# Reordered PE, ACT and DVE steps in the attention loop, and a separate staging buffer with earlier loads for the expert weights

A Trainium2 kernel in raw Bass, reviewed for correctness before it was run.

## The reference

~~~python
import numpy as np
import jax
import jax.numpy as jnp
def _softmax(x, axis=-1):
    return jax.nn.softmax(x, axis=axis)
def _gelu(x):
    return jax.nn.gelu(x, approximate=True)
def _silu(x):
    return jax.nn.silu(x)
def _sigmoid(x):
    return jax.nn.sigmoid(x)
def _layernorm(x, axis=-1, eps=1e-05):
    m = jnp.mean(x, axis=axis, keepdims=True)
    v = jnp.var(x, axis=axis, keepdims=True)
    return (x - m) / jnp.sqrt(v + eps)
def _scatter_add(tgt, idx, src, axis=0):
    return tgt.at[idx].add(src)
def _segment_sum(src, seg, n):
    return jax.ops.segment_sum(src, seg, n)
kernel_name = 'mk_adaln_d1_jaxref_r8_563a82'
def setup_inputs(seed: int=0):
    np.random.seed(seed)
    _w = jnp.asarray
    def _L0_attn_setup():
        import jax, jax.numpy as jnp
        import numpy as np
        D_HEAD = 64
        MASK_FILL = -1000000.0
        key = jax.random.key(seed)
        ks = jax.random.split(key, 5)
        batch, seq, d_model, n_heads, d_head = (4, 256, 128, 16, D_HEAD)
        bound_qkv = float(np.sqrt(6.0 / (d_model + n_heads * d_head)))
        bound_out = float(np.sqrt(6.0 / (d_head + n_heads * d_model)))
        return {'resid': jax.random.normal(ks[0], (batch, seq, d_model), dtype=jnp.float32), 'W_Q': jax.random.uniform(ks[1], (d_model, n_heads, d_head), jnp.float32, -bound_qkv, bound_qkv), 'W_K': jax.random.uniform(ks[2], (d_model, n_heads, d_head), jnp.float32, -bound_qkv, bound_qkv), 'W_V': jax.random.uniform(ks[3], (d_model, n_heads, d_head), jnp.float32, -bound_qkv, bound_qkv), 'W_out': jax.random.uniform(ks[4], (d_head, n_heads, d_model), jnp.float32, -bound_out, bound_out), 'b_out': jnp.zeros((d_model,), dtype=jnp.float32)}
    _L0_attn_in = _L0_attn_setup()
    def _L0_ffn_setup():
        import jax, jax.numpy as jnp
        import numpy as np
        from jax import lax
        D = 128
        H = 512
        E = 8
        TOPK = 2
        key = jax.random.key(seed)
        ks = jax.random.split(key, 7)
        s = 0.02
        return {'x': jax.random.normal(ks[0], (2, 256, D), dtype=jnp.float32), 'W1': jax.random.normal(ks[1], (E, D, H), dtype=jnp.float32) * s, 'b1': jnp.zeros((E, H), dtype=jnp.float32), 'W2': jax.random.normal(ks[2], (E, H, D), dtype=jnp.float32) * s, 'b2': jnp.zeros((E, D), dtype=jnp.float32), 'Wr': jax.random.normal(ks[3], (D, E), dtype=jnp.float32) * s, 'br': jnp.zeros((E,), dtype=jnp.float32)}
    _L0_ffn_in = _L0_ffn_setup()
    _L0_c = _w((lambda *s: np.random.randn(*s).astype(np.float32) * 0.05)(16, 128))
    _L0_wmod = _w((lambda *s: np.random.randn(*s).astype(np.float32) * 0.05)(128, 6 * 128) * 128 ** (-0.5))
    _d = {'L0_attn_resid': _L0_attn_in['resid'], 'L0_attn_W_Q': _L0_attn_in['W_Q'], 'L0_attn_W_K': _L0_attn_in['W_K'], 'L0_attn_W_V': _L0_attn_in['W_V'], 'L0_attn_W_out': _L0_attn_in['W_out'], 'L0_attn_b_out': _L0_attn_in['b_out'], 'L0_ffn_W1': _L0_ffn_in['W1'], 'L0_ffn_b1': _L0_ffn_in['b1'], 'L0_ffn_W2': _L0_ffn_in['W2'], 'L0_ffn_b2': _L0_ffn_in['b2'], 'L0_ffn_Wr': _L0_ffn_in['Wr'], 'L0_ffn_br': _L0_ffn_in['br'], 'L0_c': _L0_c, 'L0_wmod': _L0_wmod}
    _x0 = _d['L0_attn_resid']
    _d['L0_attn_resid'] = jax.random.normal(jax.random.fold_in(jax.random.key(seed), 1), (16, 512, 128), dtype=_x0.dtype)
    del _x0
    return _d
def reference(L0_attn_resid, L0_attn_W_Q, L0_attn_W_K, L0_attn_W_V, L0_attn_W_out, L0_attn_b_out, L0_ffn_W1, L0_ffn_b1, L0_ffn_W2, L0_ffn_b2, L0_ffn_Wr, L0_ffn_br, L0_c, L0_wmod):
    def _L0_attn_ref(resid, W_Q, W_K, W_V, W_out, b_out):
        import jax, jax.numpy as jnp
        import numpy as np
        D_HEAD = 64
        MASK_FILL = -1000000.0
        seq = resid.shape[1]
        d_head = W_Q.shape[-1]
        q = jnp.einsum('bsd,dhk->bshk', resid, W_Q)
        k = jnp.einsum('bsd,dhk->bshk', resid, W_K)
        v = jnp.einsum('bsd,dhk->bshk', resid, W_V)
        scores = jnp.einsum('bqhk,bkhd->bhqd', q, k.astype(q.dtype)) if False else jnp.einsum('bqhc,bshc->bhqs', q, k)
        scores = scores / jnp.sqrt(jnp.asarray(d_head, dtype=scores.dtype))
        causal_mask = jnp.triu(jnp.ones((seq, seq), dtype=bool), k=1)
        scores = jnp.where(causal_mask, MASK_FILL, scores)
        probs = jax.nn.softmax(scores, axis=-1)
        z = jnp.einsum('bhqs,bshc->bqhc', probs, v)
        out = jnp.einsum('bqhc,chd->bqd', z, W_out) + b_out
        return out
    def _L0_ffn_ref(x, W1, b1, W2, b2, Wr, br):
        import jax, jax.numpy as jnp
        import numpy as np
        from jax import lax
        D = 128
        H = 512
        E = 8
        TOPK = 2
        B, S, _ = x.shape
        xf = x.reshape(-1, D)
        logits = xf @ Wr + br
        topv, _ = lax.top_k(logits, TOPK)
        thresh = topv[:, TOPK - 1:TOPK]
        masked = jnp.where(logits >= thresh, logits, -jnp.inf)
        weights = jax.nn.softmax(masked, axis=-1)
        h = jax.nn.gelu(jnp.einsum('td,edh->eth', xf, W1) + b1[:, None, :], approximate=False)
        expert_out = jnp.einsum('eth,ehd->etd', h, W2) + b2[:, None, :]
        out = jnp.einsum('etd,te->td', expert_out, weights)
        return out.reshape(B, S, D)
    x = L0_attn_resid
    mod = (_silu(L0_c) @ L0_wmod).reshape(L0_c.shape[0], 6, 1, -1)
    sa, ca, ga, sb, cb, gb = (mod[:, 0], mod[:, 1], mod[:, 2], mod[:, 3], mod[:, 4], mod[:, 5])
    ga = (2 * (ga >= 0) - 1) * jnp.maximum(jnp.abs(ga), 0.25)
    gb = (2 * (gb >= 0) - 1) * jnp.maximum(jnp.abs(gb), 0.25)
    h = _layernorm(x, axis=-1) * (1 + ca) + sa
    x = x + ga * _L0_attn_ref(h, L0_attn_W_Q, L0_attn_W_K, L0_attn_W_V, L0_attn_W_out, L0_attn_b_out)
    h = _layernorm(x, axis=-1) * (1 + cb) + sb
    x = x + gb * _L0_ffn_ref(h, L0_ffn_W1, L0_ffn_b1, L0_ffn_W2, L0_ffn_b2, L0_ffn_Wr, L0_ffn_br)
    return x
_drawn_inputs = setup_inputs
def setup_inputs(seed=0):
    import zlib
    import numpy as np
    out = dict(_drawn_inputs(seed))
    spreads = {'L0_attn_b_out': (0.0, 0.338),
     'L0_ffn_b1': (0.0, 0.8),
     'L0_ffn_b2': (0.0, 0.487),
     'L0_ffn_br': (0.0, 0.46)}
    factors = {'L0_attn_W_Q': 8.0,
     'L0_attn_W_K': 8.0,
     'L0_attn_W_V': 4.134,
     'L0_attn_W_out': 4.081,
     'L0_ffn_W1': 5.97,
     'L0_ffn_W2': 5.39,
     'L0_ffn_Wr': 3.655}
    for name, (base, spread) in spreads.items():
        noise = np.random.default_rng([zlib.crc32(name.encode()), seed]).standard_normal(out[name].shape)
        drawn = base * np.exp(spread * noise) if base else spread * noise
        out[name] = jnp.asarray(drawn.astype(out[name].dtype))
    for name, factor in factors.items():
        out[name] = (out[name] * factor).astype(out[name].dtype)
    return out
~~~

## The kernel before

This version passed the check below.

Parts that the change does not touch are left out, as marked.

~~~python
from contextlib import ExitStack
import concourse.bass as bass
from concourse import mybir
F32 = mybir.dt.float32
F32R = mybir.dt.float32r
ALU = mybir.AluOpType
ACT = mybir.ActivationFunctionType
AX = mybir.AxisListType
ds = bass.ds
P = 128
EPS = 1e-5
NEG = -1e30
BIG = 3e38
GATE_MIN = 0.25
ROW_ORDER = [3, 2, 0, 1]
UNITS = [[3], [2, 0], [1]]
UNIT_END = [1, 3, 4]
ROW_AT = {3: 0, 2: 512, 0: 896, 1: 1024}
ROW_IN_BANK = {3: 0, 2: 0, 0: 384, 1: 0}
HEAD_COLS = 1280
V_CHUNKS = [[0, 1], [2, 3], [4], [5, 6], [7], [], [], []]
KEY_AT = {0: 0, 1: 512, 3: 896, 2: 1024}
def adaln_moe_kernel(nc, resid, W_Q, W_K, W_V, W_out, b_out, W1, b1, W2, b2, Wr, br, c_in, wmod, out):
    B, S, D = resid.shape
    NH, DH = W_Q.shape[1], W_Q.shape[2]
    E, _, H = W1.shape
    NT = S // P
    NP = NH // 2
    HC = H // P
    QK = NH * DH
    SCALE = float(DH) ** -0.5
    assert D == P and S == 512 and DH == 64 and NP == 8 and E == 8 and HC == 4 and B >= 3
    with ExitStack() as ctx:
        def sb(name, shape, dt=F32, at=ctx):
            return at.enter_context(nc.sbuf_tensor(name, shape, dt))
        def sem(name):
            return ctx.enter_context(nc.semaphore(name))
        banks = ctx.enter_context(nc.psum_tensor("banks", [P, 8, 512], F32))
# ... lines 39 to 76 left out
        with ExitStack() as pa:
# ... lines 78 to 100 left out
            with ExitStack() as ps:
# ... lines 102 to 130 left out
                with nc.Block() as block:
                    @block.sync
                    def _(sp):
                        sp.dma_start(x_all[:, 0:NT, :], resid[0].rearrange("(t p) d -> p t d", p=P)).then_inc(x_in, 16)
                        sp.dma_start(c_rows, c_in).then_inc(load_rows, 16)
                        sp.dma_start(b1_rows, b1.rearrange("e (c p) -> (e c) p", p=P)).then_inc(load_rows, 16)
                        sp.dma_start(wmod_sb, wmod).then_inc(load_mod, 16)
                        for dst, src, load in zip(raw_w, (W_Q, W_K, W_V), load_w):
                            sp.dma_start(dst, src.rearrange("d h c -> d (h c)")).then_inc(load, 16)
                    @block.gpsimd
                    def _(pool):
# ... lines 142 to 155 left out
                        for half in range(2):
                            pool.dma_start(raw_wo[half * DH:(half + 1) * DH, :].rearrange("p (n d) -> p n d", n=NP),
                                           wo_v[half]).then_inc(load_w[3], 16)
                        pool.wait_ge(load_kept, 64)
                    @block.tensor
                    def _(pe):
                        pe.wait_ge(pool_const, 3)
                        pe.wait_ge(load_rows, 32)
                        pe.transpose(g_bank[:, 0:B], c_rows, ident[0:B, 0:B])
                        pe.transpose(g_bank[:, B:B + E * HC], b1_rows, ident[0:E * HC, 0:E * HC]).then_inc(cols_ps, 1)
                        pe.wait_ge(silu_ok, 1)
                        pe.wait_ge(load_mod, 16)
# ... lines 168 to 172 left out
                    def _(act):
                        act.wait_ge(cols_ok, 2)
                        act.activation(e_c, c_cols, ACT.Exp, scale=-1.0).then_inc(exp_c, 1)
                        for (hi, lo), raw, load, n in zip(flat_w, raw_w + [raw_wo], load_w, (1, 1, 1, 2)):
                            act.wait_ge(load, 16 * n)
                            act.activation(hi, raw, ACT.Copy).then_inc(w_rounded, 1)
                    @block.vector
                    def _(dve):
# ... lines 181 to 186 left out
                        dve.tensor_copy(c_cols, g_bank[:, 0:B]).then_inc(cols_ok, 1)
                        dve.tensor_copy(b1_cols[:, :], g_bank[:, B:B + E * HC]).then_inc(cols_ok, 1)
                        dve.wait_ge(exp_c, 1)
                        link(dve.tensor_scalar(e1_c, e_c, 1.0, None, ALU.add))
# ... lines 191 to 238 left out
            with nc.Block() as block:
                @block.sync
                def _(sp):
                    def dup(b, p):
                        sp.wait_ge(k_hi, pair(1, b, p) + 1)
                        for h in range(2):
                            own = slice(h * DH, (h + 1) * DH)
# ... lines 246 to 248 left out
                    def body(b, first, last):
                        if first:
                            dup(0, 0)
                        for p in range(NP):
                            if p == 0 and not last:
                                sp.wait_ge(x_in, 16 * b + 16)
                                sp.dma_start(x_all[:, ds((b + 1) * NT, NT), :],
                                             resid[ds(b + 1, 1)].rearrange("b (t p) d -> p (b t) d", p=P))\
# ... lines 257 to 283 left out
                def _(pe):
# ... lines 285 to 300 left out
                    def h_transposes(b):
# ... lines 302 to 304 left out
                        mm.then_inc(lnT_ps, 1)
                    def scores(b, p, h, u, begin):
                        if h == 0 and u == 0:
                            pe.wait_ge(q_lo, pair(2, b, p) + 2)
# ... lines 309 to 321 left out
                    T_UNITS = [[(0, 0, r, r * P) for r in range(4)],
# ... lines 323 to 346 left out
                    def weigh_values(b, p):
# ... lines 348 to 358 left out
                        mm.then_inc(z_ps, 1)
                    def values(b, p, n, i):
                        t, half = i % 4, i // 4
                        if n == 0:
# ... lines 363 to 368 left out
                        split_product((q_bank, k_bank)[n], (h_hi[:, toks], h_lo[:, toks]),
                                      (wv[0][:, cols], wv[1][:, cols])).then_inc(v_ps, 1)
                    def project_out(b, part, k_taken):
                        if part == 0:
                            pe.wait_ge(z_done, pair(1, b, NP))
# ... lines 374 to 387 left out
                    def body(b, first, last):
# ... lines 389 to 391 left out
                        for p in range(NP):
                            begin = first and p == 0
                            prev, prev2 = before(b, p), two_before(b, p)
                            scores(b, p, 0, 0, begin)
                            if not (last and p == NP - 1):
                                if p > 0 and V_CHUNKS[p - 1]:
                                    banks_free = (v_done, 8 * b + V_CHUNKS[p - 1][-1] + 1)
                                elif p == 6 and not last:
                                    banks_free = (h_full, b + 2)
                                else:
                                    banks_free = None
                                k_free = {3: (o_gated, b), 5: (x_mid, b)}.get(p) if not first else None
                                project(*after(b, p), banks_free, k_free)
                            scores(b, p, 0, 1, begin)
                            scores(b, p, 0, 2, begin)
                            if not (first and p < 2):
                                weigh_values(*prev2)
                            out_parts = list(range(NT)) if p == 2 and not first else []
                            if not begin:
                                transposes(*prev, 0, first and p == 1)
                                transposes(*prev, 1, first and p == 1)
                            scores(b, p, 1, 0, begin)
                            for n, i in enumerate(V_CHUNKS[p]):
                                values(b, p, n, i)
                            if not begin:
                                transposes(*prev, 2, False)
                            if p == 4 and not first:
                                attention_T(b - 1, pair(1, b, p) + 2)
                            if p == 5 and not last:
                                pe.wait_ge(q_lo, pair(2, b, p) + 4)
                                h_transposes(b + 1)
                            if out_parts:
                                project_out(b - 1, out_parts.pop(0), pair(1, b, p) + 2)
                            scores(b, p, 1, 1, begin)
                            if not begin:
                                transposes(*prev, 3, False)
                            if out_parts:
                                project_out(b - 1, out_parts.pop(0), pair(1, b, p) + 2)
                            scores(b, p, 1, 2, begin)
                            if not begin:
                                transposes(*prev, 4, False)
                            for part in out_parts:
                                project_out(b - 1, part, None)
                    end = B - 1
                    batches(pe, body)
                    weigh_values(end, NP - 2)
                    for u in range(5):
                        transposes(end, NP - 1, u, False)
                    weigh_values(end, NP - 1)
                    for part in range(NT):
                        project_out(end, part, pair(1, end, NP))
                    attention_T(end, None)
                @block.scalar
                def _(act):
                    def h_evac(b):
                        act.wait_ge(lnT_ps, b + 1)
                        if not isinstance(b, int) or b > 0:
# ... lines 449 to 451 left out
                    def round_qk(b, p, reused):
# ... lines 453 to 455 left out
                        for h in range(2):
                            half = slice(h * DH, (h + 1) * DH)
                            act.activation(q_split[half, p % 2, h, :], q_bank[half, :], ACT.Copy).then_inc(q_hi, 1)
                        act.wait_ge(qk_ps, pair(2, b, p) + 2)
                        act.activation(k_own[:, p % 2, :], k_bank, ACT.Copy).then_inc(k_hi, 1)
                    def evac_T(b, p, u, begin):
                        act.wait_ge(t_ps, pair(5, b, p) + u + 1)
# ... lines 463 to 474 left out
                    def round_h(b):
                        act.wait_ge(h_full, b + 1)
                        if not isinstance(b, int) or b > 0:
                            act.wait_ge(qk_ps, pair(2, b, 0))
                        act.activation(h_hi[:, :], hf[:, :], ACT.Copy).then_inc(h_rounded, 1)
                    def round_z(b, p):
                        act.wait_ge(z_ps, pair(1, b, p) + 1)
                        if p == 0 and (not isinstance(b, int) or b > 0):
                            act.wait_ge(o_ps, b)
                        act.activation(z_hi[:, p, :], g_bank, ACT.Copy).then_inc(z_rounded, 1)
                    h_evac(0)
                    round_h(0)
                    round_qk(0, 0, False)
                    def body(b, first, last):
                        for p in range(NP):
                            begin = first and p == 0
                            prev = before(b, p)
                            if not (last and p == NP - 1):
                                round_qk(*after(b, p), not begin)
                            exponentials(b, p, 0, ROW_ORDER)
                            if not begin:
                                evac_T(*prev, 1, first and p == 1)
                            if not (first and p < 2) and p != 2:
                                round_z(*two_before(b, p))
                            exponentials(b, p, 1, [3])
                            for n, i in enumerate(V_CHUNKS[p]):
                                act.wait_ge(v_ps, 8 * b + i + 1)
                                act.activation(v_sb[:, i % 4, (i // 4) * 512:(i // 4) * 512 + 512],
                                               (q_bank, k_bank)[n], ACT.Copy).then_inc(v_done, 1)
                            if p == 5 and not last:
                                h_evac(b + 1)
                            if p == 6 and not last:
                                round_h(b + 1)
                            exponentials(b, p, 1, [2, 0])
                            if not begin:
                                evac_T(*prev, 3, False)
                            exponentials(b, p, 1, [1])
                            if p == 2:
                                round_z(*two_before(b, p))
                    batches(act, body)
                    round_z(B - 1, NP - 2)
                    evac_T(B - 1, NP - 1, 1, False)
                    evac_T(B - 1, NP - 1, 3, False)
                    round_z(B - 1, NP - 1)
                @block.vector
                def _(dve):
                    def ln_stats(b):
                        dve.wait_ge(x_in, 16 * b + 16)
                        for t in range(NT):
                            dve.bn_stats(stats[:, t, :], x_all[:, ds(b * NT + t, 1), :].rearrange("p a d -> p (a d)"))\
                                .then_inc(ln_stat, 1)
                        for t in range(NT):
                            wait_alone(dve, ln_stat, NT * b + t + 1)
                            dve.bn_aggr(meanvar[:, t, :], stats[:, t, :]).then_inc(ln_mv, 1)
                    def ln_apply(b):
# ... lines 530 to 532 left out
                        for t in range(NT):
                            dve.tensor_scalar(xn[:, t, :], x_all[:, ds(b * NT + t, 1), :].rearrange("p a d -> p (a d)"),
                                              meanvar[:, t, 0:1], rstd[:, t:t + 1], ALU.subtract, ALU.mult)\
                                .then_inc(ln_xn, 1)
                    def rest_h(b):
                        dve.wait_ge(h_rounded, b + 1)
                        dve.tensor_tensor(h_lo[:, :], hf[:, :], h_hi[:, :].bitcast(F32), ALU.subtract).then_inc(h_rest, 1)
                    def rest_q(b, p, h):
                        own, other = slice(h * DH, (h + 1) * DH), slice((1 - h) * DH, (2 - h) * DH)
                        dve.wait_ge(q_hi, pair(2, b, p) + h + 1)
                        dve.tensor_tensor(q_split[other, p % 2, h, :], q_bank[own, :],
                                          q_split[own, p % 2, h, :].bitcast(F32), ALU.subtract).then_inc(q_lo, 1)
                    def rest_k(b, p):
                        dve.wait_ge(k_hi, pair(1, b, p) + 1)
                        dve.tensor_tensor(k_rest[:, p % 2, :], k_bank, k_own[:, p % 2, :].bitcast(F32),
                                          ALU.subtract).then_inc(k_lo, 1)
                    def evac_T(b, p, u, begin):
                        dve.wait_ge(t_ps, pair(5, b, p) + u + 1)
# ... lines 551 to 557 left out
                        dve.tensor_copy(dst, src).then_inc(t_dve, 1)
                    def mask_and_max(b, p, h, u, early):
                        if h == 0 and u == 0 and not early:
                            wait_alone(dve, t_ps, pair(5, b, p) - 5)
# ... lines 562 to 594 left out
                    def body(b, first, last):
                        for p in range(NP):
                            begin = first and p == 0
                            early = first and p < 2
                            prev = before(b, p)
                            has_next = not (last and p == NP - 1)
                            if p == 3 and not first:
# ... lines 602 to 604 left out
                            if not begin:
                                invert_sums(*prev, 1)
                            mask_and_max(b, p, 0, 0, early)
                            if has_next:
                                rest_q(*after(b, p), 0)
                            mask_and_max(b, p, 0, 1, early)
                            if has_next:
                                rest_q(*after(b, p), 1)
                            mask_and_max(b, p, 0, 2, early)
                            if not begin:
                                evac_T(*prev, 0, first and p == 1)
                            if has_next:
                                rest_k(*after(b, p))
                            mask_and_max(b, p, 1, 0, early)
                            invert_sums(b, p, 0)
                            if not begin:
                                evac_T(*prev, 2, False)
                            if p == 6 and not last:
                                rest_h(b + 1)
                            mask_and_max(b, p, 1, 1, early)
                            mask_and_max(b, p, 1, 2, early)
                            if not begin:
                                evac_T(*prev, 4, False)
                            if p == 4 and not first:
                                add_attention(b - 1)
                            if p == 2 and not last:
                                ln_stats(b + 1)
                            if p == 3 and not last:
                                ln_apply(b + 1)
                    batches(dve, body)
                    end = B - 1
                    rest_z(end, NP - 3)
                    invert_sums(end, NP - 1, 1)
                    rest_z(end, NP - 2)
                    for u in (0, 2, 4):
                        evac_T(end, NP - 1, u, False)
                    rest_z(end, NP - 1)
                    gate_attention(end)
                    add_attention(end)
        with ExitStack() as pb:
            def sbb(name, shape, dt=F32):
                return sb(name, shape, dt, pb)
            h2_hi = sbb("h2_hi", [P, S], F32R)
            h2_lo = sbb("h2_lo", [P, S], F32R)
            w1_hi = sbb("w1_hi", [P, E, H], F32R)
            w1_lo = sbb("w1_lo", [P, E, H], F32R)
            w2_hi = sbb("w2_hi", [P, E, HC, D], F32R)
            w2_lo = sbb("w2_lo", [P, E, HC, D], F32R)
            hidden = sbb("hidden", [P, 2, HC, S])
            hid_hi = sbb("hid_hi", [P, 2, HC, S], F32R)
            hid_lo = sbb("hid_lo", [P, 2, HC, S], F32R)
            w_raw = hidden[:, :, :, :].rearrange("p a c s -> p (a c) s")
            assert H == S and E == 2 * HC and HC * D == S
            logits = sbb("logits", [P, NT, E])
            top = sbb("top", [P, NT, E])
            chosen = sbb("chosen", [P, NT, E])
            shifted = sbb("shifted", [P, NT, E])
            expd = sbb("expd", [P, NT, E])
            kept = sbb("kept", [P, NT, E])
            w_now = sbb("w_now", [P, NT, E])
            w_sum = sbb("w_sum", [P, NT])
            w_rsum = sbb("w_rsum", [P, NT])
            w_T = sbb("w_T", [E, S])
            LO = 32
            w_split = sbb("w_split", [LO + E, S], F32R)
            pick_raw = sbb("pick_raw", [LO + E, E, P])
            pick = sbb("pick", [LO + E, E, P], F32R)
            w_row = sbb("w_row", [P, S])
            y_w = sbb("y_w", [P, S])
            acc = sbb("acc", [P, S])
            y_result = sbb("y_result", [P, NT, D])
            y_bank, w_bank = banks[:, 4, :], banks[:, 5, :]
            hT_bank, wT_bank, out_bank = banks[:, 6, :], banks[0:E, 6, :], banks[:, 6, :]
            logit_bank, b2_bank = banks[:, 7, 0:NT * E], banks[:, 7, :]
            def tile_of(x, b, t):
                return x[:, ds(b * NT + t, 1), :].rearrange("p a d -> p (a d)")
            def w_parts(layer, e):
                if layer == 1:
                    return w1_hi[:, e, :], w1_lo[:, e, :]
                return tuple(w[:, e, :, :].rearrange("p c d -> p (c d)") for w in (w2_hi, w2_lo))
            def expert(b, e):
                return E * b + e
            load_w = [sem(f"load_expert_{i}") for i in range(E)]
            w_hi_ok, w_split_ok, pick_made, pick_ok = sem("w_hi_ok"), sem("w_split_ok"), sem("pick_made"), sem("pick_ok")
            r_stat, r_mv, r_eps, r_rstd, r_xn = (sem(f"r_{n}") for n in ("stat", "mv", "eps", "rstd", "xn"))
            r_T_ps, r_full, r_hi, r_lo = (sem(f"r_{n}") for n in ("T_ps", "full", "hi", "lo"))
            r_logit_ps, r_shift, r_exp, r_w, r_wT_ps, r_wT, r_w_lo, r_b2_ps = (
                sem(f"r_{n}") for n in ("logit_ps", "shift", "exp", "w", "wT_ps", "wT", "w_lo", "b2_ps"))
            r_chain = sem("r_chain")
            hid_ps, hid, hid_hi_act, hid_hi_dve, hid_lo_ok = (
                sem(n) for n in ("hid_ps", "hid", "hid_hi_act", "hid_hi_dve", "hid_lo_ok"))
            w_ps, w_out, y_ps, y_weighted, y_summed, out_ps = (
                sem(n) for n in ("w_ps", "w_out", "y_ps", "y_weighted", "y_summed", "out_ps"))
            y_begun, y_out, stored = sem("y_begun"), sem("y_out"), sem("stored")
            with nc.Block() as block:
                @block.tensor
                def _(pe):
# ... lines 702 to 721 left out
                    def first_layer(b, e, begin):
                        if e == 0:
                            pe.wait_ge(r_lo, b + 1)
                        for c in range(HC):
                            if not begin:
                                pe.wait_ge(hid, HC * expert(b, e - 1) + c + 1)
                            cols = slice(c * P, (c + 1) * P)
                            pe.matmul(banks[:, c, :], w1_hi[:, e, cols], h2_hi[:, :], start=True, stop=False)
# ... lines 730 to 732 left out
                    def second_layer(b, e, begin):
# ... lines 734 to 739 left out
                        for c in range(HC):
                            pe.wait_ge(hid_lo_ok, HC * expert(b, e) + c + 1)
                            hi, lo = hid_hi[:, e % 2, c, :], hid_lo[:, e % 2, c, :]
                            pe.matmul(y_bank, w2_hi[:, e, c, :], hi, start=(c == 0), stop=False)
# ... lines 744 to 751 left out
                    def body(b, first, last):
                        for e in range(E):
                            if first:
                                pe.wait_ge(w_split_ok, e + 1)
                            first_layer(b, e, first and e == 0)
                            if e == 0 and first:
                                weights_T(0)
                            if first and e > 0:
                                pe.wait_ge(w_split_ok, E + e)
                                if e == 1:
                                    pe.wait_ge(pick_ok, 2)
# ... lines 763 to 776 left out
                            if first and e == E - 1:
                                pe.wait_ge(w_split_ok, 2 * E)
                    norm_T(0)
                    router_logits(0)
# ... lines 781 to 815 left out
                def _(act):
                    def h_evac(b):
                        act.wait_ge(r_T_ps, b + 1)
                        if not isinstance(b, int) or b > 0:
# ... lines 820 to 825 left out
                    def round_h(b):
                        act.wait_ge(r_full, b + 1)
                        if not isinstance(b, int) or b > 0:
                            act.wait_ge(hid_ps, HC * expert(b, 0))
                        act.activation(h2_hi[:, :], hf[:, :], ACT.Copy).then_inc(r_hi, 1)
                    def round_weights(b):
                        act.wait_ge(r_wT_ps, b + 1)
                        if not isinstance(b, int) or b > 0:
                            act.wait_ge(w_ps, expert(b, 0))
                        else:
                            act.wait_ge(pick_ok, 1)
                        act.activation(w_T[:, :], wT_bank, ACT.Copy).then_inc(r_wT, 1)
                        act.activation(w_split[0:E, :], wT_bank, ACT.Copy).then_inc(r_wT, 1)
                    def weights_out(b, e, begin):
                        act.wait_ge(w_ps, expert(b, e) + 1)
                        if not begin:
                            act.wait_ge(y_weighted, expert(b, e))
                        act.activation(w_row[:, :], w_bank, ACT.Copy).then_inc(w_out, 1)
                    def hidden_chunk(b, e, c, young):
                        act.wait_ge(hid_ps, HC * expert(b, e) + c + 1)
                        if not young:
                            act.wait_ge(hid_lo_ok, HC * expert(b, e - 2) + c + 1)
                        act.activation(hidden[:, e % 2, c, :], banks[:, c, :], ACT.Gelu,
                                       bias=b1_cols[:, e * HC + c:e * HC + c + 1]).then_inc(hid, 1)
                    def round_chunk(b, e, c, young):
                        act.wait_ge(hid, HC * expert(b, e) + c + 1)
                        if not young:
                            act.wait_ge(y_ps, expert(b, e - 1))
                        act.activation(hid_hi[:, e % 2, c, :], hidden[:, e % 2, c, :], ACT.Copy).then_inc(hid_hi_act, 1)
                    def body(b, first, last):
                        for e in range(E):
                            young = first and e < 2
                            if young:
                                act.wait_ge(w_split_ok, E + HC * (e + 1))
                            hidden_chunk(b, e, 0, young)
                            hidden_chunk(b, e, 1, young)
                            round_chunk(b, e, 0, young)
                            hidden_chunk(b, e, 2, young)
                            if e == 7 and not last:
                                round_h(b + 1)
                            round_chunk(b, e, 1, young)
                            hidden_chunk(b, e, 3, young)
                            if e > 0:
                                weights_out(b, e - 1, first and e == 1)
                            elif not first:
                                weights_out(b - 1, E - 1, False)
                            if e == 0:
                                round_weights(b)
                            if e == 4 and not last:
                                h_evac(b + 1)
                            if e == 6 and not last:
                                logit_exp(b + 1)
                    def round_w(layer):
                        for e in range(E):
                            act.wait_ge(load_w[e], 16 * layer)
                            act.activation(w_parts(layer, e)[0], w_raw[:, e, :], ACT.Copy).then_inc(w_hi_ok, 1)
                    h_evac(0)
                    round_h(0)
                    round_w(1)
                    logit_exp(0)
                    round_w(2)
                    batches(act, body)
                    weights_out(B - 1, E - 1, False)
                @block.vector
                def _(dve):
                    CHAIN = 5 + NT
                    links = [0]
                    def link(b, ins):
                        links[0] += 1
                        ins.then_inc(r_chain, 1)
                        wait_alone(dve, r_chain, CHAIN * b + links[0])
# ... lines 897 to 903 left out
                    def norm_rows(b):
                        dve.wait_ge(r_rstd, b + 1)
                        for t in range(NT):
                            dve.tensor_scalar(xn[:, t, :], tile_of(x_all, b, t), meanvar[:, t, 0:1], rstd[:, t:t + 1],
                                              ALU.subtract, ALU.mult).then_inc(r_xn, 1)
                    def rest_h(b):
                        dve.wait_ge(r_hi, b + 1)
                        dve.tensor_tensor(h2_lo[:, :], hf[:, :], h2_hi[:, :].bitcast(F32), ALU.subtract)\
                            .then_inc(r_lo, 1)
                    def choose(b):
# ... lines 914 to 918 left out
                        dve.tensor_tensor(shifted[:, :, :], logits[:, :, :],
                                          top[:, :, 0:1].broadcast_to([P, NT, E]), ALU.subtract).then_inc(r_shift, 1)
                        link(b, dve.tensor_tensor(chosen[:, :, :], logits[:, :, :],
                                                  top[:, :, 1:2].broadcast_to([P, NT, E]), ALU.is_ge))
                    def weights(b):
# ... lines 924 to 928 left out
                        dve.tensor_tensor(w_now[:, :, :], kept[:, :, :], rsum, ALU.mult).then_inc(r_w, 1)
                        assert links[0] == CHAIN
                    def rest_weights(b):
                        dve.wait_ge(r_wT, 2 * b + 2)
                        dve.tensor_tensor(w_split[LO:LO + E, :], wT_bank, w_split[0:E, :].bitcast(F32), ALU.subtract)\
                            .then_inc(r_w_lo, 1)
                    def begin_sum(b, begin):
                        dve.wait_ge(r_b2_ps, b + 1)
                        if not begin:
                            dve.wait_ge(out_ps, b)
                        dve.tensor_scalar(acc[:, :], b2_bank, gate_cols[:, 1, ds(b, 1)], None, ALU.mult)\
                            .then_inc(y_begun, 1)
                    def split_w(i, layer, e):
                        hi, lo = w_parts(layer, e)
                        dve.wait_ge(w_hi_ok, i + 1)
                        dve.tensor_tensor(lo, w_raw[:, e, :], hi.bitcast(F32), ALU.subtract).then_inc(w_split_ok, 1)
                    def rest_chunk(b, e, c, young):
                        hi, full = hid_hi[:, e % 2, c, :], hidden[:, e % 2, c, :]
                        if c < 2:
                            dve.wait_ge(hid_hi_act, 2 * expert(b, e) + c + 1)
                        else:
                            dve.wait_ge(hid, HC * expert(b, e) + c + 1)
                            if not young:
                                dve.wait_ge(y_ps, expert(b, e - 1))
                            dve.tensor_copy(hi, full).then_inc(hid_hi_dve, 1)
                            dve.wait_ge(hid_hi_dve, 2 * expert(b, e) + c - 1)
                        dve.tensor_tensor(hid_lo[:, e % 2, c, :], full, hi.bitcast(F32), ALU.subtract)\
                            .then_inc(hid_lo_ok, 1)
                    def weigh_expert(b, e, begin):
                        dve.wait_ge(w_out, expert(b, e) + 1)
                        dve.wait_ge(y_ps, expert(b, e) + 1)
# ... lines 960 to 969 left out
                    def body(b, first, last):
                        for e in range(E):
                            young = first and e < 2
                            for c in range(HC):
                                if e == 7 and c == 1 and not last:
# ... lines 975 to 997 left out
                    rest_h(0)
                    choose(0)
                    for e in range(E):
                        split_w(e, 1, e)
                    weights(0)
                    for e in range(E):
                        split_w(E + e, 2, e)
                    dve.wait_ge(pick_made, 3)
                    dve.tensor_copy(pick[:, :, :], pick_raw[:, :, :]).then_inc(pick_ok, 1)
                    batches(dve, body)
                    weigh_expert(B - 1, E - 1, False)
                    finish(B - 1, False)
                @block.sync
                def _(sp):
                    for e in range(E):
                        sp.dma_start(w_raw[:, e, :], W1[e]).then_inc(load_w[e], 16)
                    for e in range(E):
                        sp.wait_ge(w_split_ok, e + 1)
                        sp.dma_start(w_raw[:, e, :].rearrange("p (c d) -> p c d", c=HC),
                                     W2[e].rearrange("(c p) d -> p c d", p=P)).then_inc(load_w[e], 16)
                    def body(b, first, last):
                        sp.wait_ge(y_out, b + 1)
                        sp.dma_start(out[ds(b, 1)].rearrange("b (t p) d -> p (b t) d", p=P), y_result[:, :, :])\
                            .then_inc(stored, 16)
                    batches(sp, body)
                    sp.wait_ge(stored, 16 * B)
_INS = ["L0_attn_resid", "L0_attn_W_Q", "L0_attn_W_K", "L0_attn_W_V", "L0_attn_W_out", "L0_attn_b_out",
        "L0_ffn_W1", "L0_ffn_b1", "L0_ffn_W2", "L0_ffn_b2", "L0_ffn_Wr", "L0_ffn_br", "L0_c", "L0_wmod"]
def kernel(**inputs):
    import numpy as _np
    import concourse.bacc as _bacc
    from concourse import mybir as _mybir
    from concourse.bass_utils import run_bass_kernel_spmd as _run
    nc = _bacc.Bacc("TRN2", target_bir_lowering=False, num_devices=1)
    arrays, args = {}, []
    for name in _INS:
        a = _np.ascontiguousarray(inputs[name])
        arrays[f"in_{name}_dram"] = a
        args.append(nc.dram_tensor(f"in_{name}_dram", a.shape, _mybir.dt.from_np(a.dtype), kind="ExternalInput").ap())
    shape = inputs["L0_attn_resid"].shape
    args.append(nc.dram_tensor("out_0_dram", shape, _mybir.dt.from_np(_np.dtype("float32")), kind="ExternalOutput").ap())
    adaln_moe_kernel(nc, *args)
    r = _run(nc, [arrays], core_ids=[0])
    return r.results[0]["out_0_dram"]
~~~

## The change

The change aims to remove stalls in both phases. In the attention loop the second value chunk, the layer-norm transposes, the attention transposes and the matching ACT and DVE steps move later, so that score units are issued sooner. In the expert phase the raw weights get their own `w_raw` buffer. The first four W2 slices stage in the still unused half `hidden[:, 1]`, so their loads start at once and expert 0's GELU no longer waits for the weight splits.

~~~diff
--- before.py
+++ after.py
@@ -410,22 +410,24 @@
                             if not begin:
                                 transposes(*prev, 0, first and p == 1)
                                 transposes(*prev, 1, first and p == 1)
                             scores(b, p, 1, 0, begin)
-                            for n, i in enumerate(V_CHUNKS[p]):
+                            for n, i in enumerate(V_CHUNKS[p][:1]):
                                 values(b, p, n, i)
                             if not begin:
                                 transposes(*prev, 2, False)
+                            for i in V_CHUNKS[p][1:]:
+                                values(b, p, 1, i)
+                            if out_parts:
+                                project_out(b - 1, out_parts.pop(0), pair(1, b, p) + 2)
+                            scores(b, p, 1, 1, begin)
+                            if not begin:
+                                transposes(*prev, 3, False)
                             if p == 4 and not first:
                                 attention_T(b - 1, pair(1, b, p) + 2)
                             if p == 5 and not last:
                                 pe.wait_ge(q_lo, pair(2, b, p) + 4)
                                 h_transposes(b + 1)
-                            if out_parts:
-                                project_out(b - 1, out_parts.pop(0), pair(1, b, p) + 2)
-                            scores(b, p, 1, 1, begin)
-                            if not begin:
-                                transposes(*prev, 3, False)
                             if out_parts:
                                 project_out(b - 1, out_parts.pop(0), pair(1, b, p) + 2)
                             scores(b, p, 1, 2, begin)
                             if not begin:
@@ -500,15 +502,15 @@
                             for n, i in enumerate(V_CHUNKS[p]):
                                 act.wait_ge(v_ps, 8 * b + i + 1)
                                 act.activation(v_sb[:, i % 4, (i // 4) * 512:(i // 4) * 512 + 512],
                                                (q_bank, k_bank)[n], ACT.Copy).then_inc(v_done, 1)
-                            if p == 5 and not last:
-                                h_evac(b + 1)
                             if p == 6 and not last:
                                 round_h(b + 1)
                             exponentials(b, p, 1, [2, 0])
                             if not begin:
                                 evac_T(*prev, 3, False)
+                            if p == 5 and not last:
+                                h_evac(b + 1)
                             exponentials(b, p, 1, [1])
                             if p == 2:
                                 round_z(*two_before(b, p))
                     batches(act, body)
@@ -618,12 +620,12 @@
                             mask_and_max(b, p, 1, 0, early)
                             invert_sums(b, p, 0)
                             if not begin:
                                 evac_T(*prev, 2, False)
+                            mask_and_max(b, p, 1, 1, early)
+                            mask_and_max(b, p, 1, 2, early)
                             if p == 6 and not last:
                                 rest_h(b + 1)
-                            mask_and_max(b, p, 1, 1, early)
-                            mask_and_max(b, p, 1, 2, early)
                             if not begin:
                                 evac_T(*prev, 4, False)
                             if p == 4 and not first:
                                 add_attention(b - 1)
@@ -652,10 +654,10 @@
             w2_lo = sbb("w2_lo", [P, E, HC, D], F32R)
             hidden = sbb("hidden", [P, 2, HC, S])
             hid_hi = sbb("hid_hi", [P, 2, HC, S], F32R)
             hid_lo = sbb("hid_lo", [P, 2, HC, S], F32R)
-            w_raw = hidden[:, :, :, :].rearrange("p a c s -> p (a c) s")
-            assert H == S and E == 2 * HC and HC * D == S
+            w_raw = sbb("w_raw", [P, E, H])
+            assert H == S and E == 2 * HC and HC * D == H
             logits = sbb("logits", [P, NT, E])
             top = sbb("top", [P, NT, E])
             chosen = sbb("chosen", [P, NT, E])
             shifted = sbb("shifted", [P, NT, E])
@@ -681,8 +683,10 @@
             def w_parts(layer, e):
                 if layer == 1:
                     return w1_hi[:, e, :], w1_lo[:, e, :]
                 return tuple(w[:, e, :, :].rearrange("p c d -> p (c d)") for w in (w2_hi, w2_lo))
+            def raw_of(layer, e):
+                return hidden[:, 1, e, :] if layer == 2 and e < HC else w_raw[:, e, :]
             def expert(b, e):
                 return E * b + e
             load_w = [sem(f"load_expert_{i}") for i in range(E)]
             w_hi_ok, w_split_ok, pick_made, pick_ok = sem("w_hi_ok"), sem("w_split_ok"), sem("pick_made"), sem("pick_ok")
@@ -854,10 +858,10 @@
                         act.activation(hid_hi[:, e % 2, c, :], hidden[:, e % 2, c, :], ACT.Copy).then_inc(hid_hi_act, 1)
                     def body(b, first, last):
                         for e in range(E):
                             young = first and e < 2
-                            if young:
-                                act.wait_ge(w_split_ok, E + HC * (e + 1))
+                            if first and e == 1:
+                                act.wait_ge(w_split_ok, E + HC)
                             hidden_chunk(b, e, 0, young)
                             hidden_chunk(b, e, 1, young)
                             round_chunk(b, e, 0, young)
                             hidden_chunk(b, e, 2, young)
@@ -877,9 +881,9 @@
                                 logit_exp(b + 1)
                     def round_w(layer):
                         for e in range(E):
                             act.wait_ge(load_w[e], 16 * layer)
-                            act.activation(w_parts(layer, e)[0], w_raw[:, e, :], ACT.Copy).then_inc(w_hi_ok, 1)
+                            act.activation(w_parts(layer, e)[0], raw_of(layer, e), ACT.Copy).then_inc(w_hi_ok, 1)
                     h_evac(0)
                     round_h(0)
                     round_w(1)
                     logit_exp(0)
@@ -940,9 +944,9 @@
                             .then_inc(y_begun, 1)
                     def split_w(i, layer, e):
                         hi, lo = w_parts(layer, e)
                         dve.wait_ge(w_hi_ok, i + 1)
-                        dve.tensor_tensor(lo, w_raw[:, e, :], hi.bitcast(F32), ALU.subtract).then_inc(w_split_ok, 1)
+                        dve.tensor_tensor(lo, raw_of(layer, e), hi.bitcast(F32), ALU.subtract).then_inc(w_split_ok, 1)
                     def rest_chunk(b, e, c, young):
                         hi, full = hid_hi[:, e % 2, c, :], hidden[:, e % 2, c, :]
                         if c < 2:
                             dve.wait_ge(hid_hi_act, 2 * expert(b, e) + c + 1)
@@ -1009,12 +1013,13 @@
                     finish(B - 1, False)
                 @block.sync
                 def _(sp):
                     for e in range(E):
-                        sp.dma_start(w_raw[:, e, :], W1[e]).then_inc(load_w[e], 16)
+                        sp.dma_start(raw_of(1, e), W1[e]).then_inc(load_w[e], 16)
                     for e in range(E):
-                        sp.wait_ge(w_split_ok, e + 1)
-                        sp.dma_start(w_raw[:, e, :].rearrange("p (c d) -> p c d", c=HC),
+                        if e >= HC:
+                            sp.wait_ge(w_split_ok, e + 1)
+                        sp.dma_start(raw_of(2, e).rearrange("p (c d) -> p c d", c=HC),
                                      W2[e].rearrange("(c p) d -> p c d", p=P)).then_inc(load_w[e], 16)
                     def body(b, first, last):
                         sp.wait_ge(y_out, b + 1)
                         sp.dma_start(out[ds(b, 1)].rearrange("b (t p) d -> p (b t) d", p=P), y_result[:, :, :])\
~~~

## The check

The check is the build for the chip, then a run in the instruction-level simulator with its race detector on. The run must end, and the outputs must be finite and agree with the reference within bounds. The ways it can end:

A. it passes
B. a data race: two accesses to the same memory (SBUF, PSUM or DRAM) that nothing orders, a PSUM bank conflict among them
C. a semaphore race: a wait that different increments can meet, or an increment or clear that is not ordered with a wait and can change what the wait sees
D. deadlock or hang: instructions wait on each other for ever, whether the build finds the cycle, the simulator stops, or the run times out
E. NaN or inf turns up in an output or on the way
F. wrong values: finite, but they differ from the reference by more than the check allows
G. a read of memory that was never written or still holds another tile's data, or an access out of bounds
H. the build refuses the kernel: no space, an operand or instruction that the hardware rules do not allow, or a check of the builder such as low-precision accumulation
I. the chip stops the program with an error

## The review, before the run

**Staging semaphores (least trusted).** SP now issues W1[0..7] and then W2[0..3] with no wait, because `sp.wait_ge(w_split_ok, e + 1)` applies only under `if e >= HC`. Both loads of one expert increment the same `load_w[e]`, by 16 each.

ACT's `act.wait_ge(load_w[e], 16 * layer)` with `layer == 1` waits for 16 and takes it to mean that W1[e] has landed. For e = 0..3, W2[e] can now be in flight before anyone has observed that 16. Eight increments from W1[0] and eight from W2[0] also make 16, and so do sixteen from W2[0] alone.

Sharing the SP queue does not help. The Trainium skill's DMA page says that completion is not FIFO per issuing engine. It also says that two in-flight DMAs on one semaphore can satisfy an intermediate wait early.

The old code closed this by a chain: W1 landed, `w_hi_ok`, `split_w`, `w_split_ok >= e + 1`, and only then the W2 issue. Giving W2 a different destination removes the overwrite hazard, but that wait also separated the semaphore's two increments.

The rest of the kernel respects this rule. `sp.wait_ge(x_in, 16 * b + 16)` precedes the next `x_all` load even though that load fills a fresh region. The total-count waits (`load_rows` at 32, `stored` at `16 * B`) are unambiguous. Waiting for 32 on `load_w[e]` is likewise sound, and e = 4..7 keep their guard.

**Staging data.**
- W2[4..7] overwrite `w_raw[:, e, :]` after `w_split_ok >= e + 1`, so both readers of W1[e] are done.
- W2[0..3] occupy `hidden[:, 1, 0..3, :]`. The first GELU writes there come at e = 1, after `act.wait_ge(w_split_ok, E + HC)` = 12, which covers 8 layer-one splits and 4 layer-two splits.
- Expert 0 writes only `hidden[:, 0]`, which no longer holds raw weights, so dropping its wait is safe.
- PE still waits `E + e` before the previous expert's second layer.
- Shapes match: each slice is [128, 512] and splits as c = 4, d = 128.

**Space.** `w_raw` adds 8 × 512 × 4 = 16 KiB per partition. The visible phase-two tensors come to about 137 KiB before that. `x_all` is 32 KiB, and the remaining kept tensors seem to be several KiB. The total is near 193 KiB, against roughly 208 KiB usable.

**Attention order.**
- At p = 5 PE now runs scores(1,1), transposes 3, then `h_transposes`. ACT runs exponentials [2, 0], `evac_T` 3, then `h_evac`. The orders agree, so there is no cycle.
- At p = 6, `project` waits `h_full >= b + 2`. ACT supplies that during p = 5, so nothing circular arises.
- `V_CHUNKS[5]` is empty, so no value chunk competes for the projection banks when `h_transposes` runs. Its `q_lo` wait of `pair(2, b, 5) + 4` covers the next pair's two `rest_q` steps.
- Splitting the value chunks puts transposes 2 between them. The visible evacuation of unit 0 on DVE does not depend on the second chunk, and `v_ps` still rises in chunk order.
- `attention_T` at p = 4 still precedes `add_attention`, and the next projection waits for `x_mid`.
- In the loop body `project_out` appears only at p = 2, where there is one value chunk, so its order against the scores is unchanged.
- Moving `rest_h` behind two masks is safe. It still waits `h_rounded`, and ACT reaches `round_h` before the exponentials that need those masks.

**Numerics and uninitialised reads.** The arithmetic is unchanged, and every staged slice is loaded before use if the semaphore means what ACT assumes. A simulator that happens to finish W1[e] first would give correct values. The ambiguous wait remains a fault for the race detector.

Chances: A 10%, B 7%, C 75%, D 2%, E 1%, F 1%, G 1%, H 3%, I 0%.

Forecast: C

## The result

The version failed with a semaphore race.

~~~text
SemaphoreRace: Activation (I-6687) waits for semaphore $151 load_expert_0 >= 16, which can be met by SP (I-8259) (incremented it to 16) and also by SP (I-8267) (incremented it to 32): on hardware the wait may pass after either.
~~~

## The repair

A later version passed the same check. Against the failing version:

~~~diff
--- before.py
+++ after.py
@@ -682,19 +682,19 @@
                 return x[:, ds(b * NT + t, 1), :].rearrange("p a d -> p (a d)")
             def w_parts(layer, e):
                 if layer == 1:
                     return w1_hi[:, e, :], w1_lo[:, e, :]
                 return tuple(w[:, e, :, :].rearrange("p c d -> p (c d)") for w in (w2_hi, w2_lo))
             def raw_of(layer, e):
                 return hidden[:, 1, e, :] if layer == 2 and e < HC else w_raw[:, e, :]
             def expert(b, e):
                 return E * b + e
-            load_w = [sem(f"load_expert_{i}") for i in range(E)]
+            load_w = [[sem(f"load_w{layer}_{e}") for e in range(E)] for layer in (1, 2)]
             w_hi_ok, w_split_ok, pick_made, pick_ok = sem("w_hi_ok"), sem("w_split_ok"), sem("pick_made"), sem("pick_ok")
             r_stat, r_mv, r_eps, r_rstd, r_xn = (sem(f"r_{n}") for n in ("stat", "mv", "eps", "rstd", "xn"))
             r_T_ps, r_full, r_hi, r_lo = (sem(f"r_{n}") for n in ("T_ps", "full", "hi", "lo"))
             r_logit_ps, r_shift, r_exp, r_w, r_wT_ps, r_wT, r_w_lo, r_b2_ps = (
                 sem(f"r_{n}") for n in ("logit_ps", "shift", "exp", "w", "wT_ps", "wT", "w_lo", "b2_ps"))
             r_chain = sem("r_chain")
             hid_ps, hid, hid_hi_act, hid_hi_dve, hid_lo_ok = (
                 sem(n) for n in ("hid_ps", "hid", "hid_hi_act", "hid_hi_dve", "hid_lo_ok"))
             w_ps, w_out, y_ps, y_weighted, y_summed, out_ps = (
@@ -875,19 +875,19 @@
                                 weights_out(b - 1, E - 1, False)
                             if e == 0:
                                 round_weights(b)
                             if e == 4 and not last:
                                 h_evac(b + 1)
                             if e == 6 and not last:
                                 logit_exp(b + 1)
                     def round_w(layer):
                         for e in range(E):
-                            act.wait_ge(load_w[e], 16 * layer)
+                            act.wait_ge(load_w[layer - 1][e], 16)
                             act.activation(w_parts(layer, e)[0], raw_of(layer, e), ACT.Copy).then_inc(w_hi_ok, 1)
                     h_evac(0)
                     round_h(0)
                     round_w(1)
                     logit_exp(0)
                     round_w(2)
                     batches(act, body)
                     weights_out(B - 1, E - 1, False)
                 @block.vector
@@ -1008,24 +1008,24 @@
                         split_w(E + e, 2, e)
                     dve.wait_ge(pick_made, 3)
                     dve.tensor_copy(pick[:, :, :], pick_raw[:, :, :]).then_inc(pick_ok, 1)
                     batches(dve, body)
                     weigh_expert(B - 1, E - 1, False)
                     finish(B - 1, False)
                 @block.sync
                 def _(sp):
                     for e in range(E):
-                        sp.dma_start(raw_of(1, e), W1[e]).then_inc(load_w[e], 16)
+                        sp.dma_start(raw_of(1, e), W1[e]).then_inc(load_w[0][e], 16)
                     for e in range(E):
                         if e >= HC:
                             sp.wait_ge(w_split_ok, e + 1)
                         sp.dma_start(raw_of(2, e).rearrange("p (c d) -> p c d", c=HC),
-                                     W2[e].rearrange("(c p) d -> p c d", p=P)).then_inc(load_w[e], 16)
+                                     W2[e].rearrange("(c p) d -> p c d", p=P)).then_inc(load_w[1][e], 16)
                     def body(b, first, last):
                         sp.wait_ge(y_out, b + 1)
                         sp.dma_start(out[ds(b, 1)].rearrange("b (t p) d -> p (b t) d", p=P), y_result[:, :, :])\
                             .then_inc(stored, 16)
                     batches(sp, body)
                     sp.wait_ge(stored, 16 * B)
 _INS = ["L0_attn_resid", "L0_attn_W_Q", "L0_attn_W_K", "L0_attn_W_V", "L0_attn_W_out", "L0_attn_b_out",
         "L0_ffn_W1", "L0_ffn_b1", "L0_ffn_W2", "L0_ffn_b2", "L0_ffn_Wr", "L0_ffn_br", "L0_c", "L0_wmod"]
 def kernel(**inputs):
~~~

## Why

The fault is one semaphore per expert counting two loads that the change put in flight together.

In the failing version SP first issues eight loads, `sp.dma_start(raw_of(1, e), W1[e]).then_inc(load_w[e], 16)`. It then issues the W2 loads, which also end in `.then_inc(load_w[e], 16)`. The wait between them was narrowed to `if e >= HC:`. For e = 0..3 nothing makes SP wait between W1[e] and W2[e], so `load_w[e]` can receive both sets of 16 at any time.

ACT consumes them with `act.wait_ge(load_w[e], 16 * layer)`. In `round_w(1)` that is a wait for 16, and it is meant to say that W1[e] has landed. Counted in whole loads, the semaphore's path is 0, 16, 32. The step to 32 is no longer ordered after the wait for 16.

The tool states exactly this: the wait on `load_expert_0` for 16 can be met by I-8259 (to 16) and by I-8267 (to 32). The two numbers differ by eight. That fits the code order, with W1[0] first, W1[1..7] after it and W2[0] as the ninth load.

The version before had a chain that closed this. ACT's wait on W1[e] came first, then `w_hi_ok`, then `split_w` with its `w_split_ok` increment, and then SP's `sp.wait_ge(w_split_ok, e + 1)` before W2[e]. The second increment could not begin until ACT had passed the first wait. The chain was needed for the shared buffer, but it also ordered the shared semaphore. The new destination `hidden[:, 1, e, :]` removed only the first need.

The repair gives each load its own semaphore: `load_w = [[sem(f"load_w{layer}_{e}") for e in range(E)] for layer in (1, 2)]`. W1 increments `load_w[0][e]`, W2 increments `load_w[1][e]`, and ACT waits with `act.wait_ge(load_w[layer - 1][e], 16)`. Each of the 16 semaphores receives exactly 16, from one DMA, so a wait for 16 can mean only that this DMA is complete.

That is a cure and not a silencing, and it keeps the early W2 loads. The declaration, the wait and the two increments all belong to it, and the repair contains nothing else. For e = 4..7 the split is not strictly required, because their guard on `w_split_ok` remains.

The repaired version passed with the attention reordering, the new `w_raw` and the moved GELU wait unchanged, so none of those caused this failure. The message names expert 0 only. Experts 1 to 3 have the same structure, but no run shows a report for them. Restoring the `w_split_ok` wait for every e should also remove the race, at the price of the early loads (not run).

## On a chip

It could do harm on a chip, though no run above shows it. The Trainium skill's DMA page says that up to 16 engines each add 1 as they finish and that two DMAs in flight on one semaphore can fill each other's count. An engine that has finished both W1[e] and W2[e] could then stand in for one still writing W1[e], and ACT would round stale bytes of `w_raw`; that takes an engine several loads behind another, and how likely that is nothing shown says.

## The review in hindsight

The review was right. The deciding step was to separate the two jobs of the removed guard: "Giving W2 a different destination removes the overwrite hazard, but that wait also separated the semaphore's two increments." From there it needed only the shared `load_w[e]` and the wait for `16 * layer` with `layer == 1`.

One clause goes too far: "and so do sixteen from W2[0] alone." Both loads span 128 partitions on the same SP queue, so both use the same 16 engines. Each engine takes descriptors in ring order, and its increment is a strongly ordered write that lands after its earlier writes. All sixteen increments of W2[0] would therefore imply that the data of W1[0] had landed. The mixed case is the real danger, for example fifteen engines done with W1[0], one of them also done with W2[0], and the sixteenth still writing. The review's "Eight increments from W1[0] and eight from W2[0]" is such a case, so the conclusion stands.

## What to carry to other kernels

When a change gives a load a new buffer and drops the wait that protected the old one, ask what else that wait ordered, above all the increments of a semaphore that both loads share. For a semaphore that several DMAs raise, check at each wait below the final total that the next DMA cannot start before that wait has passed, or before its issuer has itself waited for that count. Where two DMAs may be in flight together and are awaited one at a time, give each its own semaphore; waiting for the full total of both is also unambiguous if nothing else raises that semaphore.
